# A change to a kernel

A Trainium2 kernel in raw Bass. Each change is traced through the code before it is run; then its result is given, and at the end why.

## The inputs

From the reference program:

~~~python
kernel_name = 'mk_adaln_d2_jaxref_r4_3f2461'
~~~

The reference program's inputs, by name, type and shape:

~~~text
L0_attn_query: float32 [8, 512, 256]
L0_attn_W_Q: float32 [16, 256, 1]
L0_attn_W_K: float32 [16, 256, 1]
L0_attn_W_V: float32 [16, 256, 64]
L0_attn_W_O: float32 [256, 64, 16]
L0_ffn_router_w: float32 [256, 4]
L0_ffn_router_b: float32 [4]
L0_ffn_w1: float32 [4, 256, 1024]
L0_ffn_w3: float32 [4, 256, 1024]
L0_ffn_w2: float32 [4, 1024, 256]
L0_c: float32 [8, 256]
L0_wmod: float32 [256, 1536]
L1_attn_w_qkvw: float32 [256, 1024]
L1_attn_w_out: float32 [256, 256]
L1_ffn_Wr: float32 [256, 8]
L1_ffn_br: float32 [8]
L1_ffn_W1: float32 [8, 256, 1024]
L1_ffn_W2: float32 [8, 1024, 256]
L1_c: float32 [8, 256]
L1_wmod: float32 [256, 1536]
~~~

## The kernel

This version passes the check below. Parts that the changes do not touch are left out, as marked.

~~~python
import math
import concourse.bass as bass
from concourse import mybir
fp32 = mybir.dt.float32
i32 = mybir.dt.int32
f16 = mybir.dt.float16
ALU = mybir.AluOpType
ACT = mybir.ActivationFunctionType
AX = mybir.AxisListType
B, S, D = 8, 512, 256
T = B * S
NT = T // 128
PI = math.pi
BIGW = 39680
# ... lines 15 to 21 stand in the diff
n_xn n_xa n_xT n_v n_hi n_lo pj_ps qk rl_ps qt seld nmr pm pm_d s_ps sm mx_ps e_ps e_sb vm vm_p vr rcp fin
# ... lines 23 to 26 left out
    def wait_ge(self, sem, n):
        if self.passed.get(sem, 0) < n:
            self.passed[sem] = n
            self.e.wait_ge(sem, n)
class Serial:
    def __init__(self, lane, sem, n):
        self.lane, self.sem, self.n = lane, sem, n
    def next(self):
        if self.n:
            self.lane.wait_ge(self.sem, self.n)
        self.n += 1
        return self.sem
# ... lines 39 to 43 left out
def shaped(v, shape):
    if len(shape) == 1:
        return v
    names = "abcdef"[:len(shape)]
    return v.rearrange(f"p ({' '.join(names)}) -> p {' '.join(names)}", **dict(zip(names[1:], shape[1:])))
def program(nc, x_in, wqk_in, wv_in, wo_in, rw_in, rb_in, w1_in, w3_in, w2_in, c0_in, m0_in,
# ... lines 50 to 52 left out
    with ctx:
        def sb(name, shape, dt=fp32):
            return ctx.enter_context(nc.sbuf_tensor(name, shape, dt))
        def dram(name, shape, dt=fp32):
            return nc.dram_tensor(name, shape, dt, kind="Internal").ap()
# ... lines 58 to 68 stand in the diff
        ident = sb("ident", [128, 128])
        ident16 = sb("ident16", [128, 128], f16)
        neg16 = sb("neg16", [128, 128], f16)
        tri = sb("tri", [128, 128], f16)
# ... lines 73 to 80 stand in the diff
        half_pi = sb("half_pi", [128, 1])
        bnst = sb("bnst", [128, 4, 6])
        pcol = sb("pcol", [128, 1])
        ps = [ctx.enter_context(nc.psum_tensor(f"ps{i}", [128, 512], fp32)) for i in range(8)]
        def view(off, *shape, dt=None, parts=128):
            n = math.prod(shape)
            words = n // 2 if dt == f16 else n
            assert off + words <= BIGW, (off, shape)
            v = BIG[0:parts, off:off + words]
            return shaped(v.bitcast(dt) if dt is not None else v, shape)
        class Area:
# ... lines 92 to 100 left out
            def pair(self, *shape):
# ... lines 102 to 104 left out
        def bank(i, *shape):
            return shaped(ps[i][:, 0:math.prod(shape)], shape)
        def bank16(i):
            return shaped(ps[i][:, 0:256].bitcast(f16), (4, 128))
        def bank_pair(i):
            return ps[i][:, :].bitcast(f16).rearrange("p (k t) -> p k t", k=4)
        def steps(n, depth, t):
            return [(k, t - k) for k in reversed(range(depth)) if 0 <= t - k < n]
        area = Area(22912)
# ... lines 114 to 120 stand in the diff
        hTh, hTl = area.pair(2, T)
        QC, QS, TH = area(NT, 32), area(NT, 32), area(NT, 32)
# ... lines 123 to 129 stand in the diff
        assert lap <= 22912, lap
# ... lines 131 to 150 stand in the diff
        for i in range(NT):
# ... lines 152 to 156 left out
        class Moe:
            def __init__(self, l, E, CH, w_rt, b_rt, gated):
# ... lines 159 to 166 left out
                NS = self.NS
# ... lines 168 to 223 left out
        CV = [len(m.slabs) for m in M]
# ... lines 225 to 245 left out
        for l in range(2):
            NS = M[l].NS
            slot_base[l] = dict(
                hi=[0, 0, 0, 0] if l == 0 else [16 * len(range(k, M[0].NS, 4)) for k in range(4)],
# ... lines 250 to 254 left out
        area = Area(0)
        HF = [area.pair(2, 2048)]
        KQ = area(16, 128)
# ... lines 258 to 271 left out
        OF = area(16, 64)
        assert area.at <= 32768
        area = Area(33792)
        OI, OIT = area.ring(2, D), area.ring(2, 2, 2, 128, dt=f16)
        assert area.at <= 35584
        area = Area(35584)
        HF.append(area.pair(2, 2048))
        area = Area(36992)
# ... lines 280 to 307 left out
        NQ = 64
# ... lines 309 to 314 stand in the diff
            return (n % 2, n % 2) if n < N_IN else (2 + n % 4, 2 + n % 2)
# ... lines 316 to 327 left out
        LATE_RS = ((slice(0, 20), 24, 49, 51), (slice(24, 28), 24, 50, 52), (slice(20, 24), 28, 53, 54), (slice(28, 32), 32, 55, 56))
# ... lines 329 to 341 left out
        ov = out.rearrange("(t p) d -> p t d", p=128)
# ... lines 343 to 361 stand in the diff
                    sp.wait_ge(s["cv_lo"], at(l, "cv_lo") + c - 1)
                if c >= CV[l]:
# ... lines 364 to 370 left out
                x, n, src, k, hf = M[l].slabs[c]
                e.dma_start(shaped(st[c % 2], (k // 2, 2048 // k)),
                            src[:, hf * k // 2:(hf + 1) * k // 2, :]).then_inc(ld_cv[c % 2], 16)
            def convert_store(l, c):
# ... lines 375 to 385 left out
                x, n, src, k, hf = M[l].slabs[c]
# ... lines 387 to 389 left out
            def convert(l, c):
                if c == 0:
                    convert_load(l, 0)
# ... lines 393 to 401 stand in the diff
                    sp.wait_ge(st_cv[k], slot_base[l]["sv"] + 32 * (CV[l] // 2))
                e.dma_start(BIG16[:, i * n:(i + 1) * n], WD[l][:, i * n:(i + 1) * n]).then_inc(ld_ew, 16)
# ... lines 404 to 452 left out
            def heads_out(c):
                bh, ci = c // 4, c % 4
                for part, cut in enumerate(finish_cuts(c)):
                    sp.wait_ge(s["fin"], 2 * c + 2 * part + 2)
# ... lines 457 to 465 stand in the diff
                    sp.wait_ge(s["o_ps"], n - 3)
                k = out_slot(n)[0]
                e.dma_start(OI[k], OWv[out_tile(n)]).then_inc(ld_oi[k], 16)
# ... lines 469 to 528 left out
        def tensor(e):
            pe = Lane(e)
            def mm(o, lhsT, rhs, start, stop):
                return e.matmul(o, lhsT, rhs, start=start, stop=stop, skip_group_check=True)
            pe.wait_ge(s["konst"], 2)
            pe.wait_ge(s["silu"], 1)
            for l in range(2):
                for k in range(2):
                    last = e.transpose(pT[:, l, k, :], CS[:, l, k * 128:(k + 1) * 128], ident[0:8, 0:8])
            last.then_inc(s["cT_ps"], 1)
            def mod_columns(l):
                pe.wait_ge(s["cT"], 1)
                pe.wait_ge(ld_m[l], 16)
                if l:
                    pe.wait_ge(s["modc"], 2)
                for blk in range(4):
                    for k in range(2):
                        m = mm(pc[:, blk, :], WM[:, l, k, 128 * blk:128 * blk + 128], cT[:, l, k, :], k == 0, k == 1)
# ... lines 547 to 574 stand in the diff
                        pe.wait_ge(s["lo"], n + 1)
                        for kk in range(2):
                            for p, (a, w) in enumerate(HALVES):
                                m = mm(qkp[n // 16][:, n % 16, :], (hTh, hTl)[a][:, kk, n * 128:(n + 1) * 128], Wqk[w][:, kk, :],
                                       kk == 0 and p == 0, kk == 1 and p == 2)
                        m.then_inc(s["qk_ps"], 1)
                    if k == 2:
# ... lines 582 to 589 left out
                        m.then_inc(s["xT_ps"], 1)
            def vr_free(u):
# ... lines 592 to 598 stand in the diff
                    pe.wait_ge(s["kvf"], 4 * i + 2 * hf + 2)
                else:
                    pe.wait_ge(s["yg"], 2 * i + 1)
            def values(i):
                for hf in range(2):
# ... lines 604 to 606 left out
                    pe.wait_ge(s["lo"], i + 1)
                    for k in range(2):
                        for p, (a, w) in enumerate(HALVES):
                            m = mm(ps[4 + vr_no[u] % 2][:, :], (hTh, hTl)[a][:, k, i * 128:(i + 1) * 128],
# ... lines 611 to 628 stand in the diff
                    pe.wait_ge(s["hd"], i + 1)
                    if i:
                        pe.wait_ge(s["ht_lo"], 2 * (i - 1) + q + 1)
# ... lines 632 to 637 stand in the diff
            def heads_out(i):
                u = ("p", i, 0)
                vr_free(u)
                pe.wait_ge(s["w_lo"], 3)
                for j in range(8):
                    pe.wait_ge(s["ht_lo"], 2 * i + j // 4 + 1)
                    for p, (a, w) in enumerate(HALVES):
                        m = mm(ps[4 + vr_no[u] % 2][:, 0:256], HT[i % 2][a][:, j, :], Wo[w][:, j, :],
                               j == 0 and p == 0, j == 7 and p == 2)
                m.then_inc(s["pr_ps"], 1)
# ... lines 648 to 653 stand in the diff
                kv = KVP[i % 3]
                for j in range(2):
                    for hf in range(2):
                        for m2 in range(2):
# ... lines 658 to 663 left out
                if i % 4 != 3:
                    pe.wait_ge(s["rd"], 4 * i + 4)
                    for j in range(2):
                        for hf in range(2):
# ... lines 668 to 673 stand in the diff
            heads_out(NT - 1)
# ... lines 675 to 695 left out
            def scale_rows(l, g):
# ... lines 697 to 705 stand in the diff
                    m = gate(1, 0, ps[1 + p % 3][:, 256 * (b % 2):], b)
# ... lines 707 to 782 left out
            def second_experts():
                l, m_ = 1, M[1]
                NS = m_.NS
# ... lines 786 to 847 left out
            def gate_back(g):
                if g >= 3:
                    pe.wait_ge(s["cb_m"], at(1, "cb_m") + 4 * (g - 3) + 4)
                else:
                    pe.wait_ge(s["y"], at(1, "y") + M[1].NS)
# ... lines 853 to 858 stand in the diff
                if t in GATE_TICKS:
                    gate_pair(GATE_TICKS.index(t))
# ... lines 861 to 898 left out
            def turn_qk(c, bs):
                src = KQ.rearrange("p h (s f d) -> p d s f h", s=2, d=4)
# ... lines 901 to 1004 left out
        def vector(e):
            dve = Lane(e)
            def tt(o, a, b, op):
                return e.tensor_tensor(o, a, b, op)
            def moments(n, i):
                r = n % 4
                if n >= 4:
                    dve.wait_ge(s["bn"], 2 * (n - 4) + 2)
                e.bn_stats(bnst[:, r, :], X[:, i, :]).then_inc(s["bn"], 1)
                dve.wait_ge(s["bn"], 2 * n + 1)
                e.bn_aggr(stat[:, i, :], bnst[:, r, :]).then_inc(s["bn"], 1)
            def stats(n, i, var=None, dev=None):
                if var is None:
                    var, dev = stat[:, i - 3:i + 1, 1], rstd[:, i - 3:i + 1]
                moments(n, i)
                if n % 4 == 3:
                    g = n // 4
                    dve.wait_ge(s["bn"], 2 * n + 2)
                    e.tensor_scalar(dev, var, 1e-5, None, ALU.add).then_inc(s["rs_v"], 1)
                    dve.wait_ge(s["rs_a"], g + 1)
                    e.reciprocal(dev, dev).then_inc(s["rs_v"], 1)
            def xnorm(dst, i):
# ... lines 1027 to 1079 stand in the diff
                        dve.wait_ge(s["xT_ps"], n + 1)
                        dve.wait_ge(s["modc"], 2)
                        if n >= 5:
                            dve.wait_ge(s["lo"], n - 4)
                        for kk in range(2):
                            e.tensor_scalar(vr0[n % 5][:, kk, :], ps[6 + n % 2][:, kk * 128:(kk + 1) * 128], modT[:, 0, 2 + kk, b:b + 1],
                                            modT[:, 0, kk, b:b + 1], ALU.mult, ALU.add).then_inc(s["v_d"], 1)
                    if k == 0:
                        dve.wait_ge(s["rs_v"], 2 * (n // 4) + 2)
# ... lines 1089 to 1099 stand in the diff
                    for j, q in ((0, QC), (1, QS)):
# ... lines 1101 to 1126 stand in the diff
                    tt(HT[i % 2][1][:, 4 * q:4 * q + 4, :], ps[6 + q][:, :].rearrange("p (j n) -> p j n", j=4),
# ... lines 1128 to 1134 stand in the diff
                dve.wait_ge(s["yg"], 2 * i + 1)
                tt(X[:, i, :], X[:, i, :], YG0[i % 2], ALU.add).then_inc(s["yg"], 1)
                dve.wait_ge(s["yg"], 2 * i + 2)
# ... lines 1138 to 1144 stand in the diff
                for j, q in ((0, QC), (1, QS)):
                    for hf in range(2):
                        tt(heads_of(tm[:, j, hf * 512:hf * 512 + 512]), heads_of(ps[2 * j + hf][:, :]),
                           bc(q[:, i, 8 * hf:8 * hf + 8], 2, 64), ALU.mult).then_inc(s["rd"], 1)
                if i:
                    heads_lo(i - 1)
                if i + 2 < NT:
# ... lines 1152 to 1157 stand in the diff
            attended(NT - 1)
# ... lines 1159 to 1185 left out
            def routing(l):
                m_ = M[l]
                E, CH, NS = m_.E, m_.CH, m_.NS
# ... lines 1189 to 1442 left out
            def deviation(g):
                cut = LATE_RS[g][0]
                dve.wait_ge(s["bn"], 2 * (3 * NT + LATE_RS[g][1]))
                e.tensor_scalar(rstd[:, cut], stat[:, cut, 1], 1e-5, None, ALU.add).then_inc(s["rs_v"], 1)
            def factor(g):
                cut = LATE_RS[g][0]
# ... lines 1449 to 1488 left out
        def scalar(e):
            act = Lane(e)
            def copy(o, i):
                return e.activation(o, i, ACT.Copy)
            def root(g, dev):
                act.wait_ge(s["rs_v"], 2 * g + 1)
                e.activation(dev, dev, ACT.Sqrt).then_inc(s["rs_a"], 1)
            def row(i):
# ... lines 1497 to 1513 stand in the diff
                            act.wait_ge(s["v_d"], 2 * (n // 2) + 2)
                        else:
                            act.wait_ge(s["v_a"], 2 * (n // 2) + 2)
                        copy(hTh[:, :, n * 128:(n + 1) * 128], vr0[n % 5]).then_inc(s["hi"], 1)
                    if k == 3 and n % 2 == 0:
                        b = n // 4
                        act.wait_ge(s["xT_ps"], n + 1)
                        act.wait_ge(s["modc"], 2)
                        if n >= 5:
                            act.wait_ge(s["lo"], n - 4)
# ... lines 1524 to 1542 stand in the diff
                        cut = slice(hf * 512, hf * 512 + 512)
# ... lines 1544 to 1550 left out
                        copy(KVP[i % 3][0][:, j, cut], KVF[i % 2][:, j, cut]).then_inc(s["kv_hi"], 1)
            def heads_hi(i):
                for q in range(2):
# ... lines 1554 to 1561 stand in the diff
                    act.wait_ge(s["wug"], c - C_OUT + 1)
                else:
                    act.wait_ge(ld_cv[c % 2], slot_base[l]["cv"] + 16 * (c // 2 + 1))
                if c >= 2:
                    act.wait_ge(st_cv[c % 2], slot_base[l]["sv"] + 32 * (c // 2))
                st, pr = (M[0].st, M[0].hv) if l else (cv_st, cv_pr)
# ... lines 1568 to 1573 stand in the diff
                    heads_hi(i - 1)
                if i + 2 < NT:
# ... lines 1576 to 1583 stand in the diff
                act.wait_ge(ld_r, slot_base[l]["r"] + 32)
                copy(M[l].RW[0].rearrange(FLAT), M[l].RWf.rearrange(FLAT)).then_inc(s["rw_hi"], 1)
# ... lines 1586 to 1655 left out
            def second_experts():
                l, m_ = 1, M[1]
                NS = m_.NS
# ... lines 1659 to 1705 left out
            def merge_tick(t):
# ... lines 1707 to 1714 left out
                if 0 <= n < NT:
# ... lines 1716 to 1720 left out
                    for kk in range(2):
                        e.activation(vr1[n % 4][:, kk, :], ps[6 + n % 2][:, kk * 128:(kk + 1) * 128], ACT.Identity,
                                     bias=modT[:, 1, kk, b:b + 1], scale=modT[:, 1, 2 + kk, b:b + 1]).then_inc(s["n_v"], 1)
# ... lines 1724 to 1800 left out
            def late_root(g):
                act.wait_ge(s["rs_v"], LATE_RS[g][2])
                cut = rstd[:, LATE_RS[g][0]]
# ... lines 1804 to 1828 left out
        def gpsimd(e):
# ... lines 1830 to 1835 left out
            def tt(o, a, b, op):
                return e.tensor_tensor(o, a, b, op)
# ... lines 1838 to 1847 left out
            affine(tri[:, :], ALU.is_ge, 0.0, 0, [[1, 128]], -1).then_inc(k, 1)
            affine(stri[:, :], ALU.is_ge, 0.0, -1, [[1, 128]], -1).then_inc(k, 1)
            affine(atri[:, :], ALU.is_ge, 0.0, -1, [[-1, 128]], 1).then_inc(k, 1)
            affine(sel[:, :, :], ALU.not_equal, 1.0, 0, [[-1, 8], [0, 128]], 1).then_inc(k, 1)
# ... lines 1852 to 1858 stand in the diff
                        cut = slice(n * 128, (n + 1) * 128)
                        tt(hTl[:, :, cut], vr0[n % 5], hTh[:, :, cut], ALU.subtract).then_inc(s["lo"], 1)
            def spread_lo(i):
                for hf in range(2):
                    for j in range(2):
                        cut = slice(hf * 512, hf * 512 + 512)
# ... lines 1865 to 1867 left out
            def convert(l, c):
                pool.wait_ge(s["cv_hi"], at(l, "cv_hi") + c + 1)
                st, pr = (M[0].st, M[0].hv) if l else (cv_st, cv_pr)
                w = cv_width(l, c)
                tt(pr[c % 2][1][:, 0:w], st[c % 2][:, 0:w], pr[c % 2][0][:, 0:w], ALU.subtract).then_inc(s["cv_lo"], 1)
            spread_lo(0)
            spread_lo(1)
# ... lines 1875 to 1882 stand in the diff
# ... lines 1883 to 1894 left out
            def routing(l):
                m_ = M[l]
                NS = m_.NS
# ... lines 1898 to 1994 left out
            def values(q):
# ... lines 1996 to 2000 left out
                tt(PV[q % 2][:, 1, n:16, 0:4, :], bc(PV[q % 2][:, 1, n:16, 4, :], 2, 4), v[:, n:16], ALU.mult).then_inc(s["vm_p"], 1)
            def divide(c, part=0):
                cut = finish_cuts(c)[part]
# ... lines 2004 to 2010 stand in the diff
                pool.wait_ge(s["fin"], 2 * c + 2 * part + 1)
                tt(OF[:, cut], OF[:, cut], WT[c % 3][:, cut], ALU.mult).then_inc(s["fin"], 1)
# ... lines 2013 to 2068 left out
~~~

## The check

Each version is built for the chip and then run in the instruction-level simulator with its race detector on. The run must end, and the outputs must be finite and agree with the reference within bounds. A version can fail by a data race, a semaphore race, a deadlock, NaN or inf, wrong values, a read of memory that it has not written, or a refusal by the build. The simulator fills memory that was never written with NaN and refuses most reads of bytes that still belong to an earlier tile. The race detector takes semaphore waits and drains, with what follows from them, as order. Queue order serves between TensorE's matmuls and transposes, except in the row-tile case below; on another engine it does not order a compute instruction's write after an earlier compute instruction's read, whatever the distance. It also counts as data races, when nothing orders them, two engines on one PSUM bank and 32-partition quadrant, reads included; two matmuls from different row tiles of one tiling mode into one bank and quadrant; and two Pool instructions in which different Q7 cores both read or both write the same 16 partitions, the cores being counted from each operand's start partition. A wait on an engine's compute instruction covers its earlier compute instructions. Most reads of SBUF or PSUM bytes last written under another tensor's name are refused, padding included.

## Change 1, to the kernel above

~~~diff
--- before.py
+++ after.py
@@ -15,7 +15,7 @@
 HALVES = ((0, 0), (0, 1), (1, 0))
 FLAT = "p a b -> p (a b)"
 KONST = 15
-SIGNALS = """konst silu cT_ps cT modc_ps modc modr_ps modr modg gr_ps gr bn rs_v rs_a xn xT_ps v_a v_d hi lo qk_ps
+SIGNALS = """konst silu cT_ps cT modc_ps modc modr_ps modr modg mh_hi mh_lo gr_ps gr bn rs_v rs_a xn xT_ps v_a v_d hi lo qk_ps
 w_hi w_lo th ck_hi ck_lo kc_ps dn V_ps kvf kv_hi kv_lo cum cum_b rd hd hdT_ps ht_hi ht_lo pr_ps yg cv_hi cv_lo
 sc_ps hr hs_hi hs_hp hs_lo hT_ps hT lg_ps rw_hi rw_lo rt rt_a rt_p rt_ps it a1_a mp_ps
 tn_ps hTc up_ps su um uT_ps ut_hi ut_lo dn_ps y g_ps cb_a cb_s cb_m cb_x cb_y
@@ -58,11 +58,11 @@
         s = {n: ctx.enter_context(nc.semaphore(n)) for n in SIGNALS}
         def slots(name, n):
             return [ctx.enter_context(nc.semaphore(f"{name}{i}")) for i in range(n)]
-        ld_c, ld_w, ld_r, ld_aw, ld_ew, st_o = slots("ld_c", 1)[0], slots("ld_w", 1)[0], slots("ld_r", 1)[0], slots("ld_aw", 1)[0], slots("ld_ew", 1)[0], slots("st_o", 1)[0]
-        ld_x, ld_m = slots("ld_x", 4), slots("ld_m", 2)
+        ld_c, ld_w, ld_r, ld_aw, ld_ew, st_o = slots("ld_c", 1)[0], slots("ld_w", 2), slots("ld_r", 1)[0], slots("ld_aw", 1)[0], slots("ld_ew", 1)[0], slots("st_o", 1)[0]
+        ld_x, ld_m = slots("ld_x", 5), slots("ld_m", 3)
         ld_cv, st_cv = slots("ld_cv", 2), slots("st_cv", 2)
         st_hb, ld_hi, st_y, ld_yi = slots("st_hb", 4), slots("ld_hi", 4), slots("st_y", 2), slots("ld_yi", 3)
-        st_ow, ld_oi, ld_wu = slots("st_ow", 8), slots("ld_oi", 6), slots("ld_wu", 2)
+        st_ow, ld_oi, ld_wu = slots("st_ow", 2), slots("ld_oi", 6), slots("ld_wu", 2)
         X = sb("X", [128, NT, D])
         BIG = sb("BIG", [128, BIGW])
         BIG16 = BIG[:, :].bitcast(f16)
@@ -73,8 +73,8 @@
         atri = sb("atri", [128, 128], f16)
         stri = sb("stri", [128, 128], f16)
         ones = sb("ones", [128, 128], f16)
-        sel = sb("sel", [8, 8, 128])
-        MOD = sb("MOD", [8, 2, 6 * D])
+        sel = sb("sel", [8, 8, 128], f16)
+        MH = sb("MH", [8, 2, 2, 4 * D], f16)
         modT = sb("modT", [128, 2, 4, 8])
         stat = sb("stat", [128, NT, 2])
         rstd = sb("rstd", [128, NT])
@@ -114,7 +114,6 @@
         WM = area(2, 2, 6 * D)
         CS = area(2, D, parts=8)
         cT = area(2, 2, 8)
-        GT = area(2, 2, D, parts=8)
         wst = area(4160)
         xn0, vr0 = area.ring(6, D), area.ring(5, 2, 128)
         area = Area(0)
@@ -123,7 +122,10 @@
         DN = TH[:, 0:16, :].rearrange("p a b -> p (a b)").rearrange("p (t n) -> p t n", n=16)
         D2 = TH[:, 16:32, :].rearrange("p a b -> p (a b)").rearrange("p (t n) -> p t n", n=16)
         Wqk, Wv, Wo = area.pair(2, 32), area.pair(2, 1024), area.pair(8, D)
+        cv_at = area.at
         cv_st, cv_pr = area.ring(2, 1024), area.pairs(2, 1024)
+        MF0, GT = view(cv_at, 4 * D, parts=8), view(cv_at + 1024, 2, D, parts=8)
+        cks = view(cv_at + 2048, 2, 2, NT, 16, dt=f16)
         YG0 = area.ring(2, D)
         GB = area(8, D)
         lap = area.at
@@ -131,20 +133,22 @@
         area = Area(lap)
         KVF = area.ring(2, 2, 1024)
         KVP = area.pairs(3, 2, 1024)
-        cks = view(area.at, 2, 2, NT, 16, dt=f16)
         TM = area.ring(2, 2, 1024)
         HT = area.pairs(2, 8, 128)
-        gview = MOD.rearrange("b l (u v d) -> b l u v d", u=2, v=3)[:, :, :, 2, :]
-        cview = MOD.rearrange("b l (u v d) -> b l u v d", u=2, v=3)[:, :, :, 1, :]
+        MF = [MF0, area(4 * D, parts=8)]
         pT, pc = bank(0, 2, 2, 8), bank(4, 4, 8)
-        qkp = [bank(i, 16, 32) for i in (0, 5)]
-        cumb = [bank(2 + j, 8, 4, 16) for j in range(2)]
-        cumc, cums = bank(2, NT, 16), bank(3, NT, 16)
+        qkp = [bank(i, 16, 32) for i in (0, 3)]
+        cumb = [bank(i, 2, 4, 4, 16) for i in (0, 7)]
         weights0 = ((Wqk, 0, 64), (Wv, 64, 2112), (Wo, 2112, 4160))
-        ROWS = {3: (0, 0), 6: (0, 1), 8: (0, 2), 13: (1, 0), 15: (1, 1), 17: (1, 2)}
+        ROWS = {14: (0, 0), 16: (0, 1), 20: (1, 0), 22: (1, 1)}
         row_no = {lj: i for i, lj in enumerate(ROWS.values())}
+        T_COLUMNS, T_GATES, T_HALVES, T_GB = 18, 18, 26, (28, 29, 30, 31)
         A_TICKS = NT + 8
+        T_TANH, T_KEYS, T_SUMS, T_DIVIDE = 25, 27, 29, 31
+        AHEAD, C_FIRST = 5, 7
         GATE_TICKS = (6, 12, 18, 24)
+        def x_slot(i):
+            return i // 4 if i < 8 else 1 + i // 8
         def heads_of(ap):
             return ap.rearrange("p (h e) -> p h e", e=64)
         VR = [("v", 0, 0), ("v", 0, 1), ("v", 1, 0), ("v", 1, 1)]
@@ -309,6 +313,8 @@
         N_IN, N_LATE = 24, 28
         def finish_cuts(c):
             return (slice(0, 12), slice(12, 16)) if c == 7 else (slice(0, 16),)
+        def stored(c):
+            return 64 * (c // 2) + 64 * len(finish_cuts(c))
         def out_tile(n):
             return 4 * batch_of(n // 4) + n % 4
         def out_slot(n):
@@ -343,19 +349,22 @@
         def sync(e):
             sp = Lane(e)
             xv = x_in.rearrange("(t p) d -> p t d", p=128)
-            def load_x(i):
-                e.dma_start(X[:, 8 * i:8 * i + 8, :], xv[:, 8 * i:8 * i + 8, :]).then_inc(ld_x[i], 16)
+            def load_x(k, a, b):
+                e.dma_start(X[:, a:b, :], xv[:, a:b, :]).then_inc(ld_x[k], 16)
+            m0, m1 = (m.rearrange("(k p) n -> p k n", p=128) for m in (m0_in, m1_in))
             e.dma_start(CS[:, 0, :], c0_in).then_inc(ld_c, 16)
             e.dma_start(CS[:, 1, :], c1_in).then_inc(ld_c, 16)
-            load_x(0)
-            e.dma_start(WM[:, 0], m0_in.rearrange("(k p) n -> p k n", p=128)).then_inc(ld_m[0], 16)
-            load_x(1)
-            e.dma_start(shaped(wst[:, 0:64], (2, 32)), wqk_in.rearrange("(k p) n -> p k n", p=128)).then_inc(ld_w, 16)
-            e.dma_start(shaped(wst[:, 64:2112], (2, 1024)), wv_in.rearrange("(k p) n -> p k n", p=128)).then_inc(ld_w, 16)
-            e.dma_start(shaped(wst[:, 2112:4160], (8, 256)), wo_in.rearrange("(k p) n -> p k n", p=128)).then_inc(ld_w, 16)
-            load_x(2)
-            load_x(3)
-            e.dma_start(WM[:, 1], m1_in.rearrange("(k p) n -> p k n", p=128)).then_inc(ld_m[1], 16)
+            load_x(0, 0, 4)
+            e.dma_start(WM[:, 0, :, 0:512], m0[:, :, 0:512]).then_inc(ld_m[0], 16)
+            load_x(1, 4, 8)
+            load_x(2, 8, 16)
+            e.dma_start(shaped(wst[:, 0:64], (2, 32)), wqk_in.rearrange("(k p) n -> p k n", p=128)).then_inc(ld_w[0], 16)
+            load_x(3, 16, 24)
+            e.dma_start(WM[:, 0, :, 512:1536], m0[:, :, 512:1536]).then_inc(ld_m[1], 16)
+            load_x(4, 24, 32)
+            e.dma_start(shaped(wst[:, 64:2112], (2, 1024)), wv_in.rearrange("(k p) n -> p k n", p=128)).then_inc(ld_w[1], 16)
+            e.dma_start(WM[:, 1], m1).then_inc(ld_m[2], 16)
+            e.dma_start(shaped(wst[:, 2112:4160], (8, 256)), wo_in.rearrange("(k p) n -> p k n", p=128)).then_inc(ld_w[1], 16)
             def convert_load(l, c):
                 st = M[0].st if l else cv_st
                 if c >= 2:
@@ -393,9 +402,10 @@
                 if c + 1 < N_CV[l]:
                     convert_load(l, c + 1)
                 convert_store(l, c)
-            for i in range(NT):
-                if 2 <= i < 2 + CV[0]:
-                    convert(0, i - 2)
+            sp.wait_ge(s["mh_lo"], 2)
+            sp.wait_ge(s["kc_ps"], 2)
+            for c in range(CV[0]):
+                convert(0, c)
             def weights_in(l, i):
                 n = M[l].E * M[l].span // 32
                 for k in range(2):
@@ -457,9 +467,9 @@
                     for b in range(4):
                         r0 = (ci * 8 + bh * 4 + b) * 512
                         e.dma_start(OW[r0:r0 + 512, :].rearrange("(h t) f -> t h f", t=32)[:, cut, :],
-                                    OF[32 * b:32 * b + 32, cut, :]).then_inc(st_ow[c], 16)
+                                    OF[32 * b:32 * b + 32, cut, :]).then_inc(st_ow[c % 2], 16)
             def out_in(n):
-                sp.wait_ge(st_ow[n // 4], 64 * len(finish_cuts(n // 4)))
+                sp.wait_ge(st_ow[n // 4 % 2], stored(n // 4))
                 if 2 <= n < N_IN:
                     sp.wait_ge(s["o_ps"], n - 1)
                 if n >= N_LATE:
@@ -547,28 +557,48 @@
                 m.then_inc(s["modc_ps"], 1)
             def mod_rows(l, j):
                 n = row_no[l, j]
-                pe.wait_ge(ld_m[l], 16)
-                if n >= 3:
-                    pe.wait_ge(s["modr"], n - 2)
+                pe.wait_ge(ld_m[1 + l], 16)
+                if n >= 2:
+                    pe.wait_ge(s["modr"], n - 1)
                 for k in range(2):
-                    m = mm(ps[1 + j][0:8, :], cT[:, l, k, :], WM[:, l, k, 512 * j:512 * j + 512], k == 0, k == 1)
+                    m = mm(ps[1 + n % 2][0:8, :], cT[:, l, k, :], WM[:, l, k, 512 * (j + 1):512 * (j + 1) + 512], k == 0, k == 1)
                 m.then_inc(s["modr_ps"], 1)
+            def by_batch(o, l, cut, b):
+                mm(o, sel[0:8, b, :], MH[0:8, l, 0, cut], True, False)
+                return mm(o, sel[0:8, b, :], MH[0:8, l, 1, cut], False, True)
             def gate(l, which, o, b):
-                return mm(o[:, 0:256], sel[0:8, b, :], MOD[0:8, l, (2 + 3 * which) * D:(3 + 3 * which) * D], True, True)
+                return by_batch(o[:, 0:256], l, slice(3 * which * D, 3 * which * D + D), b)
+            def key_sums(h):
+                for j in range(2):
+                    pe.wait_ge(s["ck_lo"], 2 * h + j + 1)
+                    for m2 in range(2):
+                        s4 = cks[:, m2, j, 16 * h:16 * h + 16].rearrange("p (b c) n -> p b c n", c=4)
+                        mm(cumb[h][:, j], tri[:, :], s4, j == 0 and m2 == 0, False)
+                        for back in range(1, 4):
+                            for b in range(4):
+                                end = m2 == 1 and back == 3 and b == 3
+                                m = mm(cumb[h][:, j, b, back:4, :], ones[:, :], s4[:, b, 0:4 - back, :], False, end)
+                m.then_inc(s["kc_ps"], 1)
             mod_columns(0)
             for t in range(A_TICKS):
                 if t in ROWS:
                     mod_rows(*ROWS[t])
-                if t == 11:
+                if t == T_COLUMNS:
                     mod_columns(1)
-                if 24 <= t < 32:
-                    b = t - 24
+                if t in T_GB:
+                    p = T_GB.index(t)
+                    pe.wait_ge(s["mh_hi"], 1)
+                    pe.wait_ge(s["mh_lo"], 1)
+                    pe.wait_ge(s["modr"], 4)
+                    if p >= 2:
+                        pe.wait_ge(s["gr"], p - 1)
+                    for b in (2 * p, 2 * p + 1):
+                        m = gate(0, 0, ps[1 + p % 2][:, 256 * (b % 2):], b)
+                    m.then_inc(s["gr_ps"], 1)
+                if t == T_SUMS:
                     pe.wait_ge(s["konst"], KONST)
-                    pe.wait_ge(s["modg"], 6)
-                    pe.wait_ge(s["modr"], 6)
-                    if b >= 3:
-                        pe.wait_ge(s["gr"], b - 2)
-                    gate(0, 0, ps[1 + b % 3], b).then_inc(s["gr_ps"], 1)
+                    pe.wait_ge(s["th"], 3)
+                    key_sums(0)
                 for k, n in steps(NT, 9, t):
                     if k == 8:
                         pe.wait_ge(s["w_lo"], 1)
@@ -592,7 +622,6 @@
                 n = vr_no[u]
                 if n < 2:
                     pe.wait_ge(s["modc"], 4)
-                    pe.wait_ge(s["th"], 2)
                     return
                 kind, i, hf = VR[n - 2]
                 if kind == "v":
@@ -611,18 +640,6 @@
                                    Wv[w][:, k, hf * 512:hf * 512 + 512], k == 0 and p == 0, k == 1 and p == 2)
                     m.then_inc(s["V_ps"], 1)
             values(0)
-            pe.wait_ge(s["konst"], KONST)
-            pe.wait_ge(s["gr"], 8)
-            for j in range(2):
-                pe.wait_ge(s["ck_lo"], j + 1)
-                for m2 in range(2):
-                    s4 = cks[:, m2, j].rearrange("p (b c) n -> p b c n", c=4)
-                    mm(cumb[j], tri[:, :], s4, m2 == 0, False)
-                    for back in range(1, 4):
-                        for b in range(8):
-                            end = m2 == 1 and back == 3 and b == 7
-                            m = mm(cumb[j][:, b, back:4, :], ones[:, :], s4[:, b, 0:4 - back, :], False, end)
-            m.then_inc(s["kc_ps"], 1)
             values(1)
             def turn_heads(i):
                 for q in range(2):
@@ -632,6 +649,7 @@
                     else:
                         pe.wait_ge(s["v_a"], NT)
                         pe.wait_ge(s["v_d"], NT)
+                        pe.wait_ge(s["dn"], 12)
                     for j in range(4):
                         m = e.transpose(ps[6 + q][:, j * 128:(j + 1) * 128], TM[i % 2][:, 0, (4 * q + j) * 128:(4 * q + j + 1) * 128], ident[:, :])
                     m.then_inc(s["hdT_ps"], 1)
@@ -648,6 +666,8 @@
             for i in range(NT):
                 if i == 0:
                     pe.wait_ge(s["dn"], 6)
+                    pe.wait_ge(s["gr"], 4)
+                    pe.wait_ge(s["th"], 4)
                 else:
                     pe.wait_ge(s["rd"], 4 * i)
                 pe.wait_ge(s["kv_lo"], 4 * i + 4)
@@ -668,6 +688,10 @@
                             for m2 in range(2):
                                 m = mm(ps[2 * j + hf][:, :], atri[:, :], kv[m2][:, j, hf * 512:hf * 512 + 512], False, True)
                     m.then_inc(s["cum_b"], 1)
+                if i == 0:
+                    pe.wait_ge(s["v_a"], NT)
+                    pe.wait_ge(s["v_d"], NT)
+                    key_sums(1)
                 if i:
                     heads_out(i - 1)
             turn_heads(NT - 1)
@@ -697,9 +721,8 @@
                 b = row_tile(l, 4 * g) // 4
                 if g >= 2:
                     pe.wait_ge(s["hr"], at(l, "hr") + 8 * (g - 2) + 8)
-                mm(ps[4 + g % 2][:, :], sel[0:8, b, :], MOD[0:8, l, 3 * D:5 * D], True, True).then_inc(s["sc_ps"], 1)
+                by_batch(ps[4 + g % 2][:, :], l, slice(D, 3 * D), b).then_inc(s["sc_ps"], 1)
             def gate_pair(p):
-                pe.wait_ge(s["modg"], 12)
                 if p == 3:
                     pe.wait_ge(s["gb"], 1)
                 for b in (2 * p, 2 * p + 1):
@@ -853,6 +876,8 @@
                     pe.wait_ge(s["su"], at(1, "su") + 2 * M[1].NS)
                 gate(1, 1, ps[3 + g % 3], g).then_inc(s["g_ps"], 1)
             pe.wait_ge(s["yg"], 2 * NT)
+            pe.wait_ge(s["mh_hi"], 2)
+            pe.wait_ge(s["mh_lo"], 2)
             scale_rows(0, 0)
             for t in range(NT + 6):
                 pre_tick(0, t)
@@ -1027,53 +1052,56 @@
                 return e.tensor_scalar(dst, X[:, i, :], stat[:, i, 0:1], rstd[:, i:i + 1], ALU.subtract, ALU.mult)
             dve.wait_ge(s["cT_ps"], 1)
             e.tensor_copy(cT, pT).then_inc(s["cT"], 1)
-            for i in range(8):
-                dve.wait_ge(ld_x[0], 16)
-                stats(i, i)
             def mod_columns(l):
                 dve.wait_ge(s["modc_ps"], l + 1)
                 e.tensor_copy(modT[:, l, :, :], pc).then_inc(s["modc"], 1)
                 dve.wait_ge(s["modc"], 2 * l + 1)
                 e.tensor_scalar(modT[:, l, 2:4, :], modT[:, l, 2:4, :], 1.0, None, ALU.add).then_inc(s["modc"], 1)
-            def mod_gates(l):
-                c = Serial(dve, s["modg"], 6 * l)
-                dve.wait_ge(s["modr"], 3 * l + 3)
-                g = gview[:, l]
-                e.tensor_scalar(GT[:, l], g, -1.0, None, ALU.mult).then_inc(c.next(), 1)
-                n = c.next()
-                tt(GT[:, l], GT[:, l], g, ALU.max).then_inc(n, 1)
-                n = c.next()
-                e.tensor_scalar(GT[:, l], GT[:, l], 0.25, None, ALU.max).then_inc(n, 1)
-                n = c.next()
-                e.tensor_scalar(g, g, 0.0, 2.0, ALU.is_ge, ALU.mult).then_inc(n, 1)
-                n = c.next()
-                e.scalar_tensor_tensor(out=g, in0=g, scalar=-1.0, in1=GT[:, l], op0=ALU.add, op1=ALU.mult).then_inc(n, 1)
-                n = c.next()
-                e.tensor_scalar(cview[:, l], cview[:, l], 1.0, None, ALU.add).then_inc(n, 1)
-            def weight_lo(n):
-                pair, a, b = weights0[n]
-                dve.wait_ge(s["w_hi"], n + 1)
-                tt(pair[1].rearrange(FLAT), wst[:, a:b], pair[0].rearrange(FLAT), ALU.subtract).then_inc(s["w_lo"], 1)
+            def ahead(i):
+                g = i // 4
+                if i < NT:
+                    dve.wait_ge(ld_x[x_slot(i)], 16)
+                    moments(i, i)
+                if i % 4 == 3 and i < NT:
+                    dve.wait_ge(s["bn"], 2 * i + 2)
+                    e.tensor_scalar(rstd[:, i - 3:i + 1], stat[:, i - 3:i + 1, 1], 1e-5, None, ALU.add).then_inc(s["rs_v"], 1)
+                if i % 4 == 0 and 4 <= i <= NT:
+                    dve.wait_ge(s["rs_a"], g)
+                    e.reciprocal(rstd[:, i - 4:i], rstd[:, i - 4:i]).then_inc(s["rs_v"], 1)
+            def keys_lo(h):
+                cut = slice(16 * h, 16 * h + 16)
+                for j, src in ((0, QC), (1, QS)):
+                    dve.wait_ge(s["ck_hi"], 2 * h + j + 1)
+                    tt(cks[:, 1, j, cut], src[:, cut, 16:32], cks[:, 0, j, cut], ALU.subtract).then_inc(s["ck_lo"], 1)
+            def divide(h):
+                cut = slice(16 * h, 16 * h + 16)
+                cumc, cums = (cumb[h][:, j].rearrange("p b c n -> p (b c) n") for j in range(2))
+                dn, d2 = DN[:, cut], D2[:, cut]
+                dve.wait_ge(s["kc_ps"], h + 1)
+                dve.wait_ge(s["th"], 6)
+                c = Serial(dve, s["dn"], 6 * h)
+                tt(dn, QC[:, cut, 0:16], cumc, ALU.mult).then_inc(c.next(), 1)
+                n = c.next()
+                tt(d2, QS[:, cut, 0:16], cums, ALU.mult).then_inc(n, 1)
+                n = c.next()
+                e.scalar_tensor_tensor(out=dn, in0=dn, scalar=1e-6, in1=d2, op0=ALU.add, op1=ALU.add).then_inc(n, 1)
+                n = c.next()
+                e.reciprocal(dn, dn).then_inc(n, 1)
+                n = c.next()
+                tt(QC[:, cut, 0:16], QC[:, cut, 0:16], dn, ALU.mult).then_inc(n, 1)
+                n = c.next()
+                tt(QS[:, cut, 0:16], QS[:, cut, 0:16], dn, ALU.mult).then_inc(n, 1)
+            for i in range(AHEAD):
+                ahead(i)
             mod_columns(0)
             for t in range(A_TICKS):
-                if t + 8 < NT:
-                    dve.wait_ge(ld_x[(t + 8) // 8], 16)
-                    stats(t + 8, t + 8)
-                if t - 1 in ROWS:
-                    l, j = ROWS[t - 1]
-                    n = row_no[l, j]
-                    dve.wait_ge(s["modr_ps"], n + 1)
-                    e.tensor_copy(MOD[:, l, 512 * j:512 * j + 512], ps[1 + j][0:8, :]).then_inc(s["modr"], 1)
-                if t == 12:
+                ahead(t + AHEAD)
+                if t == T_COLUMNS + 1:
                     mod_columns(1)
-                if t in (5, 8, 10):
-                    weight_lo((5, 8, 10).index(t))
-                if t in (20, 23):
-                    mod_gates((20, 23).index(t))
-                if 25 <= t < 33:
-                    b = t - 25
-                    dve.wait_ge(s["gr_ps"], b + 1)
-                    e.tensor_copy(GB[:, b, :], ps[1 + b % 3][:, 0:256]).then_inc(s["gr"], 1)
+                if t == T_KEYS:
+                    keys_lo(0)
+                if t == T_DIVIDE:
+                    divide(0)
                 for k, n in steps(NT, 9, t):
                     if k == 3 and n % 2:
                         b = n // 4
@@ -1089,11 +1117,6 @@
                         if n >= 6:
                             dve.wait_ge(s["xT_ps"], n - 5)
                         xnorm(xn0[n % 6], n).then_inc(s["xn"], 1)
-            dve.wait_ge(s["modg"], 12)
-            dve.wait_ge(s["qk_ps"], NT)
-            for j, src in ((0, QC), (1, QS)):
-                dve.wait_ge(s["ck_hi"], j + 1)
-                tt(cks[:, 1, j], src[:, :, 16:32], cks[:, 0, j], ALU.subtract).then_inc(s["ck_lo"], 1)
             def spread(i):
                 for hf in range(2):
                     dve.wait_ge(s["V_ps"], 2 * i + hf + 1)
@@ -1101,26 +1124,16 @@
                         if i >= 2:
                             dve.wait_ge(s["kv_lo"], 4 * (i - 2) + 2 * hf + j + 1)
                         cut = slice(hf * 512, hf * 512 + 512)
-                        dve.wait_ge(s["th"], 4)
+                        dve.wait_ge(s["th"], 3 if i < 16 else 6)
                         tt(heads_of(KVF[i % 2][:, j, cut]), heads_of(ps[4 + vr_no["v", i, hf] % 2][:, :]),
                            bc(q[:, i, 16 + 8 * hf:24 + 8 * hf], 2, 64), ALU.mult).then_inc(s["kvf"], 1)
+            dve.wait_ge(s["modc_ps"], 2)
+            dve.wait_ge(s["modr_ps"], 4)
             dve.wait_ge(s["w_lo"], 3)
             dve.wait_ge(s["lo"], NT)
             spread(0)
-            dve.wait_ge(s["kc_ps"], 1)
-            c = Serial(dve, s["dn"], 0)
-            tt(DN, QC[:, :, 0:16], cumc, ALU.mult).then_inc(c.next(), 1)
-            n = c.next()
-            tt(D2, QS[:, :, 0:16], cums, ALU.mult).then_inc(n, 1)
-            n = c.next()
-            e.scalar_tensor_tensor(out=DN, in0=DN, scalar=1e-6, in1=D2, op0=ALU.add, op1=ALU.add).then_inc(n, 1)
-            n = c.next()
-            e.reciprocal(DN, DN).then_inc(n, 1)
-            n = c.next()
-            tt(QC[:, :, 0:16], QC[:, :, 0:16], DN, ALU.mult).then_inc(n, 1)
-            n = c.next()
-            tt(QS[:, :, 0:16], QS[:, :, 0:16], DN, ALU.mult).then_inc(n, 1)
             spread(1)
+            keys_lo(1)
             def heads_lo(i):
                 for q in range(2):
                     dve.wait_ge(s["ht_hi"], 2 * i + q + 1)
@@ -1128,7 +1141,7 @@
                        HT[i % 2][0][:, 4 * q:4 * q + 4, :], ALU.subtract).then_inc(s["ht_lo"], 1)
             def attended(i):
                 dve.wait_ge(s["pr_ps"], i + 1)
-                dve.wait_ge(s["gr"], 8)
+                dve.wait_ge(s["gr"], 4)
                 if i >= 2:
                     dve.wait_ge(s["yg"], 2 * (i - 2) + 2)
                 tt(YG0[i % 2], ps[4 + vr_no["p", i, 0] % 2][:, 0:256], GB[:, i // 4, :], ALU.mult).then_inc(s["yg"], 1)
@@ -1138,7 +1151,7 @@
                 stats(NT + i, i)
             for i in range(NT):
                 dve.wait_ge(s["cum"], i + 1)
-                dve.wait_ge(s["dn"], 6)
+                dve.wait_ge(s["dn"], 6 if i < 16 else 12)
                 if i >= 2:
                     dve.wait_ge(s["hdT_ps"], 2 * (i - 2) + 2)
                 tm = TM[i % 2]
@@ -1152,6 +1165,8 @@
                     spread(i + 2)
                 dve.wait_ge(s["rd"], 4 * i + 4)
                 tt(tm[:, 0], tm[:, 0], tm[:, 1], ALU.add).then_inc(s["hd"], 1)
+                if i == 0:
+                    divide(1)
                 if i:
                     attended(i - 1)
             heads_lo(NT - 1)
@@ -1497,17 +1512,43 @@
                 return rstd[:, i - 3:i + 1]
             act.wait_ge(ld_c, 32)
             e.activation(CS, CS, ACT.Silu).then_inc(s["silu"], 1)
-            root(0, row(3))
-            root(1, row(7))
             def weight_hi(n):
                 pair, a, b = weights0[n]
-                act.wait_ge(ld_w, 48)
+                act.wait_ge(ld_w[min(n, 1)], 32 if n else 16)
                 copy(pair[0].rearrange(FLAT), wst[:, a:b]).then_inc(s["w_hi"], 1)
+            def keys(h):
+                cut = slice(16 * h, 16 * h + 16)
+                act.wait_ge(s["konst"], KONST)
+                act.wait_ge(s["qk_ps"], 16 * h + 16)
+                e.activation(TH[:, cut, :], qkp[h], ACT.Tanh).then_inc(s["th"], 1)
+                act.wait_ge(s["th"], 3 * h + 1)
+                e.activation(QC[:, cut], TH[:, cut], ACT.Sin, bias=half_pi[:, 0:1], scale=PI / 4).then_inc(s["th"], 1)
+                e.activation(QS[:, cut], TH[:, cut], ACT.Sin, scale=PI / 4).then_inc(s["th"], 1)
+                for j, src in ((0, QC), (1, QS)):
+                    act.wait_ge(s["th"], 3 * h + 2 + j)
+                    copy(cks[:, 0, j, cut], src[:, cut, 16:32]).then_inc(s["ck_hi"], 1)
+            def modulation_hi(l):
+                act.wait_ge(s["modg"], 6 * l + 6)
+                copy(MH[:, l, 0, :], MF[l]).then_inc(s["mh_hi"], 1)
+            root(0, row(3))
             for t in range(A_TICKS):
-                if t + 8 < NT and (t + 8) % 4 == 3:
-                    root((t + 8) // 4, row(t + 8))
-                if t in (5, 8, 10):
-                    weight_hi((5, 8, 10).index(t))
+                if t + AHEAD < NT and (t + AHEAD) % 4 == 3:
+                    root((t + AHEAD) // 4, row(t + AHEAD))
+                if t in (5, 16, 20):
+                    weight_hi((5, 16, 20).index(t))
+                if t - 1 in ROWS:
+                    l, j = ROWS[t - 1]
+                    n = row_no[l, j]
+                    act.wait_ge(s["modr_ps"], n + 1)
+                    copy(MF[l][:, 512 * j:512 * j + 512], ps[1 + n % 2][0:8, :]).then_inc(s["modr"], 1)
+                if t == T_HALVES:
+                    modulation_hi(0)
+                if t - 1 in T_GB:
+                    p = T_GB.index(t - 1)
+                    act.wait_ge(s["gr_ps"], p + 1)
+                    copy(GB[:, 2 * p:2 * p + 2, :].rearrange(FLAT), ps[1 + p % 2][:, :]).then_inc(s["gr"], 1)
+                if t == T_TANH:
+                    keys(0)
                 for k, n in steps(NT, 9, t):
                     if k == 4:
                         if n % 2:
@@ -1524,19 +1565,6 @@
                         for kk in range(2):
                             e.activation(vr0[n % 5][:, kk, :], ps[6 + n % 2][:, kk * 128:(kk + 1) * 128], ACT.Identity,
                                          bias=modT[:, 0, kk, b:b + 1], scale=modT[:, 0, 2 + kk, b:b + 1]).then_inc(s["v_a"], 1)
-            act.wait_ge(s["konst"], KONST)
-            for j in range(2):
-                act.wait_ge(s["qk_ps"], 16 * j + 16)
-                e.activation(TH[:, 16 * j:16 * j + 16, :], qkp[j], ACT.Tanh).then_inc(s["th"], 1)
-            act.wait_ge(s["th"], 2)
-            e.activation(QC, TH, ACT.Sin, bias=half_pi[:, 0:1], scale=PI / 4).then_inc(s["th"], 1)
-            e.activation(QS, TH, ACT.Sin, scale=PI / 4).then_inc(s["th"], 1)
-            act.wait_ge(s["modg"], 12)
-            act.wait_ge(s["w_lo"], 3)
-            act.wait_ge(s["lo"], NT)
-            for j, src in ((0, QC), (1, QS)):
-                act.wait_ge(s["th"], 3 + j)
-                copy(cks[:, 0, j], src[:, :, 16:32]).then_inc(s["ck_hi"], 1)
             def spread_hi(i):
                 for hf in range(2):
                     for j in range(2):
@@ -1554,8 +1582,6 @@
                     act.wait_ge(s["hdT_ps"], 2 * i + q + 1)
                     if i >= 2:
                         act.wait_ge(s["pr_ps"], i - 1)
-                    if i == 0:
-                        act.wait_ge(s["kc_ps"], 1)
                     copy(HT[i % 2][0][:, 4 * q:4 * q + 4, :], ps[6 + q][:, :].rearrange("p (j n) -> p j n", j=4)).then_inc(s["ht_hi"], 1)
             def convert(l, c):
                 if l and c >= C_OUT:
@@ -1568,6 +1594,7 @@
                 w = cv_width(l, c)
                 copy(pr[c % 2][0][:, 0:w], st[c % 2][:, 0:w]).then_inc(s["cv_hi"], 1)
             spread_hi(0)
+            keys(1)
             spread_hi(1)
             for i in range(NT):
                 if i:
@@ -1576,8 +1603,10 @@
                     spread_hi(i + 2)
                 if i and (i - 1) % 4 == 3:
                     root(8 + (i - 1) // 4, row(i - 1))
-                if 2 <= i < 2 + CV[0]:
-                    convert(0, i - 2)
+                if i == C_FIRST - 3:
+                    modulation_hi(1)
+                if C_FIRST <= i < C_FIRST + CV[0]:
+                    convert(0, i - C_FIRST)
             heads_hi(NT - 1)
             root(15, row(NT - 1))
             def router_hi(l):
@@ -1852,7 +1881,38 @@
             e.tensor_copy(ident16[:, :], ident[:, :]).then_inc(k, 1)
             e.tensor_scalar(neg16[:, :], ident[:, :], -1.0, None, ALU.mult).then_inc(k, 1)
             iota(pcol[:, :], [[0, 1]], 0, 1).then_inc(k, 1)
+            def weight_lo(n):
+                pair, a, b = weights0[n]
+                pool.wait_ge(s["w_hi"], n + 1)
+                tt(pair[1].rearrange(FLAT), wst[:, a:b], pair[0].rearrange(FLAT), ALU.subtract).then_inc(s["w_lo"], 1)
+            def gates(l, step):
+                g = MF[l].rearrange("b (v d) -> b v d", v=4)[:, 0:4:3, :]
+                c = Serial(pool, s["modg"], 6 * l + step)
+                pool.wait_ge(s["modr"], 2 * l + 2)
+                n = c.next()
+                if step == 0:
+                    o = e.tensor_scalar(GT, g, 0.0, 2.0, ALU.is_ge, ALU.mult)
+                elif step == 1:
+                    o = e.tensor_scalar(GT, GT, -1.0, None, ALU.add)
+                elif step == 2:
+                    o = tt(g, g, GT, ALU.mult)
+                elif step == 3:
+                    o = e.tensor_scalar(g, g, 0.25, None, ALU.max)
+                elif step == 4:
+                    o = tt(g, g, GT, ALU.mult)
+                else:
+                    o = e.tensor_scalar(MF[l][:, 2 * D:3 * D], MF[l][:, 2 * D:3 * D], 1.0, None, ALU.add)
+                o.then_inc(n, 1)
+            def modulation_lo(l):
+                pool.wait_ge(s["mh_hi"], l + 1)
+                tt(MH[:, l, 1, :], MF[l], MH[:, l, 0, :], ALU.subtract).then_inc(s["mh_lo"], 1)
             for t in range(A_TICKS):
+                if T_GATES <= t < T_GATES + 6:
+                    gates(0, t - T_GATES)
+                if t == T_HALVES + 1:
+                    modulation_lo(0)
+                if t in (6, 17, 21):
+                    weight_lo((6, 17, 21).index(t))
                 for st, n in steps(NT, 9, t):
                     if st == 6:
                         pool.wait_ge(s["hi"], n + 1)
@@ -1875,8 +1935,13 @@
             for i in range(NT):
                 if i + 2 < NT:
                     spread_lo(i + 2)
-                if 2 <= i < 2 + CV[0]:
-                    convert(0, i - 2)
+                if i < 3:
+                    gates(1, 2 * i)
+                    gates(1, 2 * i + 1)
+                if i == 4:
+                    modulation_lo(1)
+                if C_FIRST <= i < C_FIRST + CV[0]:
+                    convert(0, i - C_FIRST)
             def pre_tick(l, t):
                 m_ = M[l]
                 for st, i in steps(NT, 7, t):
@@ -2004,7 +2069,7 @@
                 o = OF.rearrange("p q (f d) -> p q f d", d=4)[:, cut]
                 pool.wait_ge(s["rcp"], c + part + 1)
                 if c >= 1:
-                    pool.wait_ge(st_ow[c - 1], 64)
+                    pool.wait_ge(st_ow[(c - 1) % 2], stored(c - 1))
                 tt(o, OB[c % 2][:, cut, :, 0:4], bc(OB[c % 2][:, cut, :, 4], 3, 4), ALU.mult).then_inc(s["fin"], 1)
             def weigh(c, part=0):
                 cut = finish_cuts(c)[part]
~~~

### Trace

1. The diff, hunk by hunk.
 - SIGNALS gains `mh_hi`, `mh_lo`. `ld_w` becomes 2 slots, `ld_x` 5, `ld_m` 3, `st_ow` 2.
 - `sel` becomes f16; `MOD` is replaced by the f16 pair `MH`. `GT` moves; `MF0`, `GT` and `cks` become views over the `cv_st`/`cv_pr` words, and MF[1] is a new area after HT.
 - PSUM: `qkp` uses banks 0 and 3, `cumb` banks 0 and 7, rows and GB gates banks 1 and 2.
 - Tick constants change: T_TANH 25, T_KEYS 27, T_SUMS 29, T_DIVIDE 31, with A_TICKS = 40.
 - Sync: loads are split; conversions wait for `mh_lo` 2 and `kc_ps` 2; `st_ow` alternates with `stored(c)`.
 - PE: `mod_rows` on two banks, `by_batch`, `key_sums(h)` in two halves.
 - DVE: `ahead`, `keys_lo(h)`, `divide(h)`; divide(0) runs inside the tick loop, divide(1) after the first attention tile.
 - Act: `keys(h)`, `modulation_hi`, row and GB copies. Pool: `weight_lo`, `gates`, `modulation_lo`.
 - `st_ow` waits in Pool's division now use `stored(c - 1)`.

2. Space. From Area(0): hTh/hTl 8192 words, QC/QS/TH 3072 (11264), weight pairs 64 + 2048 + 2048 (15424), cv 4096 (19520), YG0 512, GB 2048, so `lap` = 22080, within 22912. Then KVF 4096, KVP 6144, TM 4096, HT 2048 reach 38464, and MF[1] ends at 39488 of BIGW 39680. That leaves 192 words, or 768 bytes, so it fits.

3. Do the views over the cv buffers collide with conversion? MF0 takes words 0 to 1024, GT 1024 to 1536, cks 2048 to 3072. Sync waits `sp.wait_ge(s["mh_lo"], 2)` and `sp.wait_ge(s["kc_ps"], 2)` before the first `convert`. The second `mh_lo` follows Pool's gates(1) chain and `mh_hi`; the second `kc_ps` follows the PE reads of cks. Those two waits order the reuse.

4. Does DVE overwrite WM, wst or vr0 when KVF is first written? KVF starts at 22080 and WM at 22912. Before spread(0), DVE waits `modc_ps` 2, `modr_ps` 4, `w_lo` 3 and `lo` NT, covering the PE reads of WM, Pool's reads of wst and the last vr0 reads.

5. Bank 0 across its uses: PE writes qkp[0] for n = 0..15 at ticks 8 to 23, Act reads it in keys(0) at tick 25, and PE reuses it for key_sums(0) at tick 29 after `pe.wait_ge(s["th"], 3)`. The third `th` follows the tanh, so bank 0 is handed over in order.

6. `th` counts. `keys(h)` increments `th` three times: tanh, the sine for QC, the sine for QS. keys(0) takes it to 3, keys(1) to 6. keys(0) runs on Act at tick 25; keys(1) is placed after Act's whole tick loop, behind `spread_hi(0)`. PE's new waits are `th` 3 at tick 29 and `th` 4 before attention. DVE's spread waits `3 if i < 16 else 6`.

7. Now `divide(h)`: it waits `dve.wait_ge(s["kc_ps"], h + 1)` and then `dve.wait_ge(s["th"], 6)` for both values of h. Is 6 reachable when h = 0? The call is `if t == T_DIVIDE: divide(0)`, at tick 31 of the DVE loop, ahead of that tick's `steps(NT, 9, t)`. No earlier DVE wait on `th` exists, so Lane does not skip this one.

8. What does DVE still owe after tick 31's divide? Its stage 3 handles odd n: `if k == 3 and n % 2`, at tick n + 3. Tile 29 falls at tick 32 and tile 31 at tick 34. Stage 0 has finished its tiles by then: n = 31 falls at tick 31 itself, in `steps`, after the divide. So with DVE held, xnorm(31) and the `v_d` increments of tiles 29 and 31 do not happen.

9. Following the sixth `th` back: keys(1) first waits `act.wait_ge(s["qk_ps"], 16 * h + 16)`, which is 32. PE's 32nd `qk_ps` is n = 31 at tick 39, after `pe.wait_ge(s["lo"], n + 1)`, i.e. 32. Pool's `lo` for n = 31 waits `pool.wait_ge(s["hi"], n + 1)`, 32. Act's `hi` for odd n = 31 waits `act.wait_ge(s["v_d"], 2 * (n // 2) + 2)`, 32. DVE raises `v_d` by two per odd tile; through tile 27 (tick 30) it stands at 28. Act therefore stops even at n = 29, which needs 30.

10. The cycle closes: DVE at tick 31 waits for `th` 6; `th` 6 needs Act to finish its tick loop and `qk_ps` 32; both need `v_d` increments that DVE issues at ticks 32 and 34. Could the engine run past the wait? Each compute engine has its own instruction stream, and ScalarE and VectorE queues are strict FIFO in the Trainium skill's account of engine queues, so the later stage-3 operations stay behind the wait. No other printed line increments `th`, and `th` stands at 3.

11. Is the wait there for a reason that lets a different count apply? DN is tiles 0..15 of TH and D2 tiles 16..31, so D2's first half occupies TH rows 16 to 23, which keys(1)'s tanh writes. The wait for 6 orders that overlap, but no schedule can satisfy it at tick 31.

12. Remaining places. `stored(c)`: 64·(c // 2) + 64 per even or odd slot, 128 more for c = 7's two parts, giving 192 + 128 = 320 on slot 1, which matches four stores per part of 16. GT on Pool: `g` picks row groups 0 and 3 of MF[l], shape (2, D), the same as GT; all operands are SBUF. `ld_w[0]` reaches 16 and `ld_w[1]` 32, matching weight_hi. DVE row copies are gone and Act's copies raise `modr` instead, so gates' `modr` 2 and 4 are met by ticks 17 and 23.

13. Weighing: the space, the cv overlays and the bank reuse hold on the printed lines. The wait on `th` 6 inside divide(0) cannot be met on any schedule, since its producer lies behind work that DVE itself has yet to issue. Nothing earlier on the page fails. The forecast is a run that stops with DVE, Act, Pool and PE all waiting, around tick 31.

Verdict before the run: it deadlocks (chance of passing: 3 in 100).

### Result

The version failed with a data race.

~~~text
RaceCondition: Single-core race (core 0)
READ(BIG) without proper synchronization with prior op WRITE(BIG) that updates ld_m2 to 16, but this READ only waited on ld_m2 >= 0. The prior op is SDMA packets on HWDGE queue of SP (qSPDynamicHW) engines 0,1,2,3,4,5,6,7,8,9,10,11,12,13,14,15 (#11 on engine 0).
Prior Instruction I-4037 :  SP DMACopy out=[dt.float32@BIG_set+25984:[[39680, 128], [1536, 2], [1, 1536]]] in=[dt.float32@in_m1_set:[[1536, 128], [196608, 2], [1, 1536]]] queue=qSPDynamicHW mode=Copy oob_is_err=True cce_op=AluOpType.bypass single_packet=False ant_dge_precooked=True  update:S[ld_m2]+=16
Current Instruction I-11137 :  PE Matmult wait:S[modc]>=2 out=[dt.float32@ps4_set:[[512, 128], [1, 8]]] in=[dt.float32@BIG_set+29584:[[39680, 128], [1, 8]], dt.float32@BIG_set+25984:[[39680, 128], [1, 128]]] start_tensor_calc=True stop_tensor_calc=False tile_size=(128, 128) tile_position=(0, 0) 
~~~

## Trying a fix

The message pairs SP's load I-4037 of `in_m1` into `WM[:, 1]` at word 25984, whose completion raises `ld_m2` to 16, with PE matmul I-11137 reading that word having waited on `ld_m2` only for 0. The matmul is `mod_columns(1)`: word 29584 is `cT` for layer 1. Its `pe.wait_ge(ld_m[l], 16)` names `ld_m[1]`, which the split loads gave to the second part of `m0`. `ld_m[2 * l]` selects 0 and 2; `mod_rows` already uses `ld_m[1 + l]`. Steps 7 to 11's deadlock still lies ahead: `divide(0)` waits for `th` 6 because `D2`'s first half lies in `TH` rows keys(1) writes. Giving each half its own 16 rows makes `3 * h + 3` enough, without a new wait on Act.

~~~diff
--- before.py
+++ after.py
@@ -120,6 +120,6 @@
         hTh, hTl = area.pair(2, T)
         QC, QS, TH = area(NT, 32), area(NT, 32), area(NT, 32)
-        DN = TH[:, 0:16, :].rearrange("p a b -> p (a b)").rearrange("p (t n) -> p t n", n=16)
-        D2 = TH[:, 16:32, :].rearrange("p a b -> p (a b)").rearrange("p (t n) -> p t n", n=16)
+        DN, D2 = ([TH[:, 16 * h + v:16 * h + v + 8, :].rearrange("p a b -> p (a b)").rearrange("p (t n) -> p t n", n=16)
+                   for h in range(2)] for v in (0, 8))
         Wqk, Wv, Wo = area.pair(2, 32), area.pair(2, 1024), area.pair(8, D)
         cv_at = area.at
@@ -549,5 +549,5 @@
             def mod_columns(l):
                 pe.wait_ge(s["cT"], 1)
-                pe.wait_ge(ld_m[l], 16)
+                pe.wait_ge(ld_m[2 * l], 16)
                 if l:
                     pe.wait_ge(s["modc"], 2)
@@ -1077,7 +1077,7 @@
                 cut = slice(16 * h, 16 * h + 16)
                 cumc, cums = (cumb[h][:, j].rearrange("p b c n -> p (b c) n") for j in range(2))
-                dn, d2 = DN[:, cut], D2[:, cut]
+                dn, d2 = DN[h], D2[h]
                 dve.wait_ge(s["kc_ps"], h + 1)
-                dve.wait_ge(s["th"], 6)
+                dve.wait_ge(s["th"], 3 * h + 3)
                 c = Serial(dve, s["dn"], 6 * h)
                 tt(dn, QC[:, cut, 0:16], cumc, ALU.mult).then_inc(c.next(), 1)
~~~

Layer 1's column matmuls now wait for the load that fills their weights. `divide(0)` needs `th` 3, which keys(0) supplies at tick 25, and writes only `TH` rows 0 to 15, so keys(1) cannot collide with it. Each scratch half holds 8·32 = 256 words, the 16·16 required. The remaining risk is a further slip hidden behind these two, such as the conversion count after `C_FIRST` or a left-out use of `DN`; the printed waits otherwise agree. Chance of passing: 77 in 100.

The patched version passed the check.

The run confirms the two corrections together; it does not show that either would pass alone, and the patched version was not run on a chip. The patch cures the race by making the columns of layer 1 wait for their own load. It lowers the count of step 7's wait from 6 to 3 for `h` = 0 and leaves it at 6 for `h` = 1. No other printed wait on `ld_m` needs mending. In the forecast, "writes only `TH` rows 0 to 15" holds within `TH`; `divide(0)` also writes `QC` and `QS`.

## Why change 1 failed

The deciding rule is from the Trainium skill's DMA page: only a DMA's full increment means that all its data has landed, and a shared queue is no substitute for a wait; here the wait was on the full increment of an earlier load. Before the change, `ld_m[1]` signalled the whole of `WM[:, 1]`, so the same wait was sound. Now the first PE wait on `ld_m[2]` is in `mod_rows(1, 0)` at tick 20, after the columns of tick 18. A chip could therefore multiply by stale words.

The trace in hindsight. No step checked `ld_m`. Step 1 noted only that the slots became three, and step 13's "Nothing earlier on the page fails" is false: the columns of tick 18 fail before tick 31, so the verdict named the wrong failure. Step 4 looked at the PE reads of WM only as something a later write must follow, never at the load before them. Listing each slot's producer and waiter would have shown the fault: the diff changes `mod_rows`, but leaves the wait in `mod_columns`, which stands outside it.

Steps 7, 9 and 10 hold on the printed lines, and the deadlock is a second fault, due later, at tick 31. No run reached it.

Step 8 contradicts itself: it says that stage 0 has finished its tiles, yet tile 31 comes after the divide, so it has not.

To carry over. When a change splits a DMA load and renumbers its semaphore slots, list every wait on that array, unchanged lines included, and match each to the load that fills the bytes it guards. Do this before following later faults.
